# A change to a kernel

A Trainium2 kernel in raw Bass. Each change is traced through the code before it is run; then its result is given, and at the end why.

## The inputs

The reference program's inputs, by name, type and shape:

~~~text
x: float32 [32, 64, 256]
ctx_2048: float32 [32, 64, 256]
g_xattn: float32 [1]
g_ffn: float32 [1]
L0_xattn_gamma: float32 []
L0_ffn_router_weight: float32 [16, 256]
L0_ffn_router_bias: float32 [16]
L0_ffn_gate_up_proj: float32 [16, 256, 512]
L0_ffn_gate_up_proj_bias: float32 [16, 512]
L0_ffn_down_proj: float32 [16, 256, 256]
L0_ffn_down_proj_bias: float32 [16, 256]
~~~

## The kernel

This version passes the check below. Parts that the changes do not touch are left out, as marked.

~~~python
from contextlib import ExitStack
import concourse.bass as bass
from concourse import mybir
F32 = mybir.dt.float32
BF16 = mybir.dt.bfloat16
U32 = mybir.dt.uint32
I32 = mybir.dt.int32
ALU = mybir.AluOpType
ACT = mybir.ActivationFunctionType
AX = mybir.AxisListType
IndexOnAxis = bass.IndirectOffsetOnAxis
P = 128
EPS = 1e-5
ALPHA = 1.702
LIMIT = 7.0
HEADS = 8
TOPK = 4
MROW = 96
MB_PARTS = 3
def flamingo_gated_kernel(nc, x, ctx_in, g_xattn, g_ffn, gamma, router_w, router_b,
                          gate_up, gate_up_b, down, down_b, out):
    NB, CH, L = x.shape
    DH = CH // HEADS
    E, H, F2 = gate_up.shape
    D = F2 // 2
    TOK = NB * CH
    NT = TOK // P
    PAIRS = 2 * HEADS
    HC = H // P
    SCALE = float(DH) ** -0.5
    NPROD = 6
    STK = NPROD * DH
    REGION = P + TOK
    ROWS = E * REGION + P
    YSLOTS = 12
    PW = H + E
    MT = (TOK * TOPK - E) // P + E
    MWORDS = (MT + 5) // 4
    SKIP = 2 * TOK * TOPK
# ... lines 40 to 43 left out
    stacks = nc.dram_tensor("stacks", [NT, 2 * NPROD, P, L], BF16, kind="Internal").ap()
    att_raw = nc.dram_tensor("att_raw", [NB * 2, P, L], F32, kind="Internal").ap()
    rden_dram = nc.dram_tensor("rden_dram", [NB * HEADS, L], F32, kind="Internal").ap()
    xd = nc.dram_tensor("xd", [ROWS, PW], F32, kind="Internal").ap()
    yd = nc.dram_tensor("yd", [TOPK * TOK, H], F32, kind="Internal").ap()
    with ExitStack() as stack:
        def sb(name, shape, dt):
            return stack.enter_context(nc.sbuf_tensor(name, shape, dt))
        def sem(name):
            return stack.enter_context(nc.semaphore(name))
        bank = [stack.enter_context(nc.psum_tensor(f"bank{i}", [P, 512], F32)) for i in range(8)]
        S1, ST = bank[0:2], bank[2:4]
        PV, MVB, HB, RB = bank[4:8]
        GU, XTB, ATB, YB = bank[0:2], bank[2], bank[3], bank[4:6]
        wgu = sb("wgu", [P, E, HC, F2], F32)
        wdn = sb("wdn", [P, E, HC, H], F32)
        xs = sb("xs", [P, NT, L], F32)
# ... lines 61 to 70 left out
        qf = work[:, 5632:5888]
# ... lines 72 to 76 left out
        ysb = work[:, o:o + 4 * H].rearrange("p (s f) -> p s f", s=4)
        o += 4 * H
        xT = work[:, o:o + 2 * H].rearrange("p (s f) -> p s f", s=2)
        o += 2 * H
        actT = work[:, o:o + 2 * D].rearrange("p (s f) -> p s f", s=2)
        o += 2 * D
        gub = work[:, o:o + 2 * F2].rearrange("p (s f two) -> p s f two", s=2, two=2)
        o += 2 * F2
        glu = work[:, o:o + 2 * D].rearrange("p (s f) -> p s f", s=2)
        o += 2 * D
        act = work[:, o:o + 2 * D].rearrange("p (s f) -> p s f", s=2)
        assert o + 2 * D <= 7680
        yk = area[:].rearrange("p (s k f) -> p s k f", s=YSLOTS, k=TOPK)
        st1 = sb("st1", [P, 6], F32)
        mv1 = sb("mv1", [P, 2, 2], F32)
        rs1 = sb("rs1", [P, 2, 2], F32)
        st2 = sb("st2", [P, 6], F32)
        mv2 = sb("mv2", [P, 2, 2], F32)
        rs2 = sb("rs2", [P, 2, 2], F32)
        mx = sb("mx", [P, 2, PAIRS], F32)
        mrem = sb("mrem", [P, 2, PAIRS], F32)
        mpart = sb("mpart", [P, 2, MB_PARTS, PAIRS], BF16)
        mT = sb("mT", [MB_PARTS * PAIRS, 2, P], BF16)
        nat = sb("nat", [P, 2, L], F32)
        den = sb("den", [P, 2, 32], F32)
        rden = sb("rden", [P, 2, 32], F32)
        rdb = sb("rdb", [P, L], F32)
        pay = sb("pay", [P, 2, PW], F32)
        hT = sb("hT", [P, HC, P], F32)
        zpay = sb("zpay", [P, PW], F32)
        wr = sb("wr", [P, HC, E], F32)
        wr_nat = sb("wr_nat", [E, H], F32)
        br = sb("br", [P, E], F32)
        lg = sb("lg", [P, E], F32)
# ... lines 111 to 124 left out
        minus_half = sb("minus_half", [P, 1], F32)
        ident = sb("ident", [P, P], F32)
        identb = sb("identb", [P, P], BF16)
        before = sb("before", [P, P], BF16)
# ... lines 129 to 137 left out
        cnt, tiles_of, ends, begins, base, started, done, held = (sb(n, [P, E], F32) for n in
            ("cnt", "tiles_of", "ends", "begins", "base", "started", "done", "held"))
        cnti = sb("cnti", [P, 2, E], I32)
        sums = work[:, 4096:4096 + E * E].rearrange("p (a e) -> p a e", a=E)
        ntab = sb("ntab", [P, 4], F32)
        etab = sb("etab", [1, 4 * MWORDS + 2], F32)
        word = sb("word", [1, MWORDS], F32)
        tab_row = sb("tab_row", [1, MT], I32)
        tab_word = sb("tab_word", [1, MWORDS], I32)
        idxc = sb("idxc", [P, 4], U32)
        names = """passed x_in small_in w_in bias_in consts gates_ready wr_T wr_ready
            stats1 var1 var2 rstd1 q_ready k1_ready q1_ready kr_ready rem_ready k2_ready q2_ready split_ready stats1_link
            scores scores_T max_ready exp_ready pv_ready mpart_ready mpart_link m_T m_T_copied
            v_T v_T_copied o_copied rden_ready x1_ready x1_link stats2 stats2_link rstd2 h_ready h_T
            h_T_copied logits route_link route1 ranks route2 scattered counts table_link tile_rows_ready tile_rows_T table_ready stacks_set half_set zpay_set late_link late_consts
            x_T x_T_copied gu_ready act_T act_T_copied y_ready y_copied biased gate_ready sig_ready act_link
            act_ready dest_ready wts_link wts_ready exp_w fin_ready rd_out zero_in x_in_next x_in_late setup_link sum_link pow_link""".split()
        S = {n: sem(n) for n in names}
        parts_out = [sem(f"parts_out{i}") for i in range(2)]
        stk_in = [sem(f"stk_in{i}") for i in range(4)]
        mrow_in = [sem(f"mrow_in{i}") for i in range(4)]
        cs_in = [sem(f"cs_in{i}") for i in range(2)]
        cv_in = [sem(f"cv_in{i}") for i in range(2)]
        o_out = sem("o_out")
        nat_in = [sem(f"nat_in{i}") for i in range(2)]
        rdb_in = sem("rdb_in")
        sc_out = [sem(f"sc_out{i}") for i in range(2)]
        xt_in = [sem(f"xt_in{i}") for i in range(4)]
        y_out = [sem(f"y_out{i}") for i in range(4)]
        yk_in = [sem(f"yk_in{i}") for i in range(YSLOTS)]
        fin_out = sem("fin_out")
        class Step:
            def __init__(self, half, odd):
                self.half, self.odd, self.loop = half, odd, not isinstance(half, int)
            def on(self, lag):
                return self.loop or 0 <= 2 * self.half + self.odd - lag < NT
            def tile(self, lag):
                a, odd = divmod(self.odd - lag, 2)
                return 2 * self.half + 2 * a + odd, self.half + a, odd
            def least(self, v, small):
                return self.loop or v >= small
        LAST = NT + 5
        def steps(eng, body):
            for t in range(-2, 6):
                body(Step(t // 2, t % 2))
            with eng.Fori(3, 7) as half:
                body(Step(half, 0))
                body(Step(half, 1))
            for t in range(14, LAST):
                body(Step(t // 2, t % 2))
        def wait(eng, step, s, v):
            if step.least(v, 1):
                eng.wait_ge(s, v)
        def settle(eng):
            eng.sem_inc(S["passed"], 1)
        def chain(eng, s, per, u):
            count = [0]
            def link(ins):
                count[0] += 1
                assert count[0] <= per
                ins.then_inc(s, 1)
                eng.wait_ge(s, u * per + count[0])
            return link
        def chunk_loop(eng, body):
            for i in range(-1, 4):
                body(i // 4, i % 4)
            last = (MT - 1) // 4
            with eng.Fori(1, last) as quarter:
                for r in range(4):
                    body(quarter, r)
            for i in range(4 * last, MT + 2):
                body(i // 4, i % 4)
        def etile(quarter, r, lag):
            a, slot = divmod(r - lag, 4)
            i = 4 * quarter + 4 * a + slot
            return i, quarter + a, slot, (not isinstance(i, int)) or 0 <= i < MT
        def tile_rows(rows, u):
            return rows[bass.ds(P * u, P)].rearrange("(a d) l -> d a l", d=DH)
        def experts_of(eng, quarter):
            held_word = eng.value_load(tab_word[0:1, bass.ds(quarter, 1)], min_val=0, max_val=2 ** 24 - 1)
            return lambda k: (held_word >> (4 * (k + 2))) & (E - 1)
        block = stack.enter_context(nc.Block())
        @block.sync
        def _(sp):
            sp.dma_start(xs[:, 0], tile_rows(x_rows, 0)).then_inc(S["x_in"], 16)
            sp.dma_start(cs[:, 0], tile_rows(ctx_rows, 0)).then_inc(cs_in[0], 16)
            sp.dma_start(xs[:, 1], tile_rows(x_rows, 1)).then_inc(S["x_in"], 16)
            for t in (2, 3):
                sp.dma_start(xs[:, t], tile_rows(x_rows, t)).then_inc(S["x_in_next"], 16)
            sp.dma_start(gates[:, 0:1], g_xattn.rearrange("(a b) -> a b", a=1).to_broadcast([P, 1])).then_inc(S["small_in"], 16)
            sp.dma_start(gates[:, 1:2], g_ffn.rearrange("(a b) -> a b", a=1).to_broadcast([P, 1])).then_inc(S["small_in"], 16)
# ... lines 229 to 231 left out
            def stack_read(s, u, uh, r, b):
                sp.wait_ge(parts_out[r], 48 * (uh + 1))
                settle(sp)
                wait(sp, s, S["scores_T"], PAIRS * (u - 2) + HEADS * (b + 1))
                settle(sp)
                src = stacks[bass.ds(u, 1)].rearrange("o (two i) (d a) l -> (o i d) two a l", two=2, a=PAIRS)
                slot = 2 * r + b
                sp.dma_start(stk[0:STK, slot], src[:, :, HEADS * b:HEADS * (b + 1)]).then_inc(stk_in[slot], 16)
            def bias_load(to, rows, four):
                some = slice(4 * four, 4 * four + 4)
                sp.dma_start(to[:, some], rows[some].unsqueeze(0).to_broadcast([P, 4, rows.shape[1]])).then_inc(S["bias_in"], 16)
            def slot_bias(slot):
                sp.wait_ge(S["scores_T"], HEADS * (2 * NT - 3 + slot))
                bias_load(bias_gu, gate_up_b, slot)
            def body(s):
                t = None if s.loop else 2 * s.half + s.odd
                if s.on(3):
                    u, uh, r = s.tile(3)
# ... lines 250 to 253 left out
                if s.on(0):
                    stack_read(s, *s.tile(0), 1)
                if t == 0:
                    for v in range(4, NT):
                        sp.dma_start(xs[:, v], tile_rows(x_rows, v)).then_inc(S["x_in_late"], 16)
                if s.on(-2) and (s.loop or t > -2):
                    u, uh, r = s.tile(-2)
# ... lines 261 to 265 left out
                if s.on(-1):
                    u, uh, r = s.tile(-1)
# ... lines 268 to 278 left out
                if s.on(3):
                    u, uh, r = s.tile(3)
# ... lines 281 to 286 left out
                if s.on(2):
                    u, uh, r = s.tile(2)
# ... lines 289 to 293 left out
                    sp.dma_start(den[:, r], src[DH].rearrange("a (s i) -> a s i", s=8)).then_inc(nat_in[r], 16)
                    wait(sp, s, S["x1_ready"], u - 1)
                    settle(sp)
                    sp.dma_start(nat[:, r], src[0:DH]).then_inc(nat_in[r], 16)
                if t == NT + 2:
                    slot_bias(3)
                if s.on(-1):
                    if t == -1:
                        sp.wait_ge(S["stacks_set"], 2)
                    stack_read(s, *s.tile(-1), 0)
                if t == NT:
                    bias_load(bias_dn, down_b, 0)
                if s.on(0):
                    expert = s.tile(0)[0]
# ... lines 308 to 313 left out
                if t in range(4):
                    sp.wait_ge(S["zpay_set"], 1)
                    to = xd[4 * t * REGION:4 * (t + 1) * REGION].rearrange("(e r) f -> r e f", e=4)
                    sp.dma_start(to[0:P], zpay[:].unsqueeze(1).to_broadcast([P, 4, PW])).then_inc(S["zero_in"], 16)
                if t == 4:
                    sp.dma_start(xd[E * REGION:ROWS], zpay[:]).then_inc(S["zero_in"], 16)
                if t == NT - 2:
                    bias_load(bias_dn, down_b, 1)
# ... lines 322 to 327 left out
            sp.wait_ge(S["tile_rows_ready"], 1)
            sp.wait_ge(S["zero_in"], 16 * (E // 4 + 1))
            for r in range(2):
                sp.wait_ge(sc_out[r], 16 * TOPK * NT // 2)
            def expert_loads(quarter, r):
                i, iq, slot, on = etile(quarter, r, -1)
                if on:
                    if not isinstance(iq, int) or iq >= 1:
                        sp.wait_ge(S["x_T"], i - 3)
                        sp.wait_ge(S["dest_ready"], i - 3)
                    row = sp.value_load(tab_row[0:1, bass.ds(i, 1)], min_val=0, max_val=ROWS - P)
                    sp.dma_start(xt[:, slot], xd[bass.ds(row, P)]).then_inc(xt_in[slot], 16)
# ... lines 340 to 345 left out
            for u in range(NT):
                sp.wait_ge(S["fin_ready"], u + 1)
                if u + YSLOTS < NT:
                    sp.dma_start(yk[:, u], yv[u + YSLOTS]).then_inc(yk_in[u], 16)
                sp.dma_start(tile_rows(out_rows, u), xs[:, u]).then_inc(fin_out, 16)
            sp.wait_ge(fin_out, 16 * NT)
        @block.gpsimd
        def _(pool):
            nc.gpsimd.memset(minus_half[:], -0.5).then_inc(S["half_set"], 1)
            pool.wait_ge(S["half_set"], 1)
            nc.gpsimd.memset(stk[:, :, 0].bitcast(F32), 0.0).then_inc(S["stacks_set"], 1)
            nc.gpsimd.memset(zpay[:, 0:H], 0.0)
            nc.gpsimd.memset(zpay[:, H:PW].bitcast(U32), SKIP).then_inc(S["zpay_set"], 1)
            def constants():
# ... lines 360 to 369 left out
                nc.gpsimd.iota(iota_i[:, 0], pattern=[[0, TOPK], [1, E]], base=0, channel_multiplier=0)
                nc.gpsimd.iota(iota_i[:, 1], pattern=[[TOK, TOPK], [0, E]], base=0, channel_multiplier=0)
                nc.gpsimd.iota(iota_i[:, 2], pattern=[[0, TOPK], [REGION, E]], base=P, channel_multiplier=0)
                link(nc.gpsimd.iota(tok_i[:], pattern=[[P, NT]], base=0, channel_multiplier=1))
                nc.gpsimd.tensor_copy(iota_f[:], iota_i[:])
                link(nc.gpsimd.tensor_copy(tok_f[:], tok_i[:]))
                nc.gpsimd.tensor_copy(tok_f[:], tok_f[:]).then_inc(S["consts"], 1)
                pool.wait_ge(S["consts"], 1)
                nc.gpsimd.memset(etab[:], 0.0)
                nc.gpsimd.memset(upto[:], 1.0)
                nc.gpsimd.tensor_scalar(minus_row[:], tok_f[:, 0:1], float(-P), float(-P), ALU.mult, ALU.add)
                nc.gpsimd.tensor_copy(tile_no[:], tok_f[:, 0:1]).then_inc(S["late_link"], 1)
                pool.wait_ge(S["late_link"], 1)
                nc.gpsimd.affine_select(out=upto[:], in_=upto[:], compare_op=ALU.is_ge, fill=0.0, base=0,
                                        pattern=[[1, E], [-1, E]], channel_multiplier=0).then_inc(S["late_consts"], 1)
            def rstd(rs, u, r, got, done):
                pool.wait_ge(got, u + 1)
                settle(pool)
                nc.gpsimd.tensor_tensor(rs[:, r, 1:2], rs[:, r, 0:1], minus_half[:], ALU.pow).then_inc(done, 1)
            def max_parts(s, b):
                n = 2 * s.tile(0)[0] + b
                b = b % 2
                pool.wait_ge(S["max_ready"], HEADS * (n + 1))
                link = chain(pool, S["mpart_link"], 3, n)
                wait(pool, s, S["m_T"], n - 1)
                settle(pool)
                link(nc.gpsimd.tensor_copy(mpart[:, b, 0], mx[:, b]))
                link(nc.gpsimd.tensor_tensor(mrem[:, b], mx[:, b], mpart[:, b, 0], ALU.subtract))
                settle(pool)
                link(nc.gpsimd.tensor_copy(mpart[:, b, 1], mrem[:, b]))
                nc.gpsimd.tensor_tensor(mpart[:, b, 2], mrem[:, b], mpart[:, b, 1], ALU.subtract).then_inc(S["mpart_ready"], 1)
            def scatter_rows(s, choices):
                u, uh, r = s.tile(5)
                pool.wait_ge(S["route2"], u + 1)
                settle(pool)
                for k in choices:
                    nc.gpsimd.indirect_dma_start(out=xd, out_offset=IndexOnAxis(slots[:, r, k:k + 1], 0),
                                                 in_=pay[:, r], in_offset=None).then_inc(sc_out[r], 16)
            def body(s):
                t = None if s.loop else 2 * s.half + s.odd
                tail = not s.loop and t > NT
                if t == -1:
                    constants()
                if s.on(1):
                    max_parts(s, -1)
                if s.on(4):
                    u, uh, r = s.tile(4)
                    rstd(rs2, u, r, S["var2"], S["rstd2"])
                if s.on(5):
                    scatter_rows(s, range(TOPK) if tail else (0,))
                if s.on(-2):
                    u, uh, r = s.tile(-2)
                    pool.wait_ge(S["k1_ready"], u + 1)
                    nc.gpsimd.tensor_tensor(kr[:], cs[:, r], parts[:, r, K1], ALU.subtract).then_inc(S["kr_ready"], 1)
                    rstd(rs1, u, r, S["var1"], S["rstd1"])
                if s.on(0):
                    max_parts(s, 0)
                if s.on(3):
                    u, uh, r = s.tile(3)
                    pool.wait_ge(nat_in[r], 32 * (uh + 1))
                    pool.wait_ge(rdb_in, 16 * (u + 1))
                    link = chain(pool, S["x1_link"], 1, u)
                    link(nc.gpsimd.tensor_tensor(nat[:, r], nat[:, r], rdb[:], ALU.mult))
                    nc.gpsimd.tensor_tensor(xs[:, u], xs[:, u], nat[:, r], ALU.add).then_inc(S["x1_ready"], 1)
                if s.on(-2):
                    u, uh, r = s.tile(-2)
                    pool.wait_ge(S["q1_ready"], u + 1)
                    nc.gpsimd.tensor_tensor(qf[:], qf[:], parts[:, r, Q1], ALU.subtract).then_inc(S["rem_ready"], 1)
                if s.on(5) and not tail:
                    scatter_rows(s, (1,))
                if s.on(-2):
                    u, uh, r = s.tile(-2)
                    pool.wait_ge(S["k2_ready"], u + 1)
                    nc.gpsimd.tensor_tensor(parts[:, r, K3], kr[:], parts[:, r, K2], ALU.subtract)
                    pool.wait_ge(S["q2_ready"], u + 1)
                    nc.gpsimd.tensor_tensor(parts[:, r, Q3], qf[:], parts[:, r, Q2], ALU.subtract).then_inc(S["split_ready"], 1)
                if s.on(5) and not tail:
                    scatter_rows(s, (2, 3))
            steps(pool, body)
            def scatter(quarter, r):
                i, iq, slot, on = etile(quarter, r, 2)
                if on:
                    pool.wait_ge(S["y_copied"], i + 1)
                    settle(pool)
                    nc.gpsimd.indirect_dma_start(out=yd, out_offset=IndexOnAxis(idxc[:, slot:slot + 1], 0),
                                                 in_=ysb[:, slot], in_offset=None, bounds_check=TOPK * TOK - 1,
                                                 oob_is_err=False).then_inc(y_out[slot], 16)
            chunk_loop(pool, scatter)
        @block.scalar
        def _(act_e):
            def body(s):
# ... lines 461 to 466 left out
                for b in range(2):
                    for j in range(HEADS):
                        if s.on(1):
                            u = s.tile(1)[0]
                            n = PAIRS * u + HEADS * b + j
                            act_e.wait_ge(S["scores_T"], n + 1)
                            wait(act_e, s, S["pv_ready"], 2 * (2 * u + b - 1) + j // 4 + 1)
                            nc.scalar.activation(prob[:, j], ST[j % 2][:], ACT.Exp, scale=SCALE).then_inc(S["exp_ready"], 1)
                        at = HEADS * b + j
                        if s.on(-2):
                            u, uh, r = s.tile(-2)
                            if at == 5:
                                act_e.wait_ge(cs_in[r], 16 * (uh + 1))
                                wait(act_e, s, parts_out[r], 48 * uh)
                                wait(act_e, s, S["split_ready"], u)
                                nc.scalar.copy(parts[:, r, K1], cs[:, r]).then_inc(S["k1_ready"], 1)
                            if at == 10:
                                act_e.wait_ge(S["q_ready"], u + 1)
                                nc.scalar.copy(parts[:, r, Q1], qf[:]).then_inc(S["q1_ready"], 1)
                            if at == 9:
                                act_e.wait_ge(S["kr_ready"], u + 1)
                                nc.scalar.copy(parts[:, r, K2], kr[:]).then_inc(S["k2_ready"], 1)
                            if at == 13:
                                act_e.wait_ge(S["rem_ready"], u + 1)
                                nc.scalar.copy(parts[:, r, Q2], qf[:]).then_inc(S["q2_ready"], 1)
                        if at == 8 and s.on(0):
                            t, th, r = s.tile(0)
                            act_e.wait_ge(S["v_T"], t + 1)
                            wait(act_e, s, S["pv_ready"], 4 * (t - 1))
                            nc.scalar.copy(vt[:, r, :, :, 0:DH],
                                           HB[:, 0:2 * P].rearrange("p (c j v) -> p c j v", c=2, j=PAIRS)).then_inc(S["v_T_copied"], 1)
                        if j == 3 and (s.on(0) if b else s.on(1)):
                            n = 2 * s.tile(0)[0] + b - 1
                            rm = (b - 1) % 2
                            slot = (2 * s.odd + b - 1) % 4
                            act_e.wait_ge(S["m_T"], n + 1)
                            wait(act_e, s, mrow_in[(slot - 2) % 4], 16 * ((s.half if 2 * s.odd + b - 1 >= 0 else s.half - 1) + (1 if slot >= 2 else 0)))
                            nc.scalar.copy(mT[:, rm], MVB[0:MB_PARTS * PAIRS, 0:P // 2].bitcast(BF16)).then_inc(S["m_T_copied"], 1)
                        if j == 3 and (s.on(1) if b else s.on(2)):
                            n = 2 * s.tile(0)[0] + b - 3
                            act_e.wait_ge(S["pv_ready"], 2 * (n + 1))
                            wait(act_e, s, o_out, 16 * n)
                            nc.scalar.copy(osb[:], PV[:]).then_inc(S["o_copied"], 1)
                        if j == 4:
                            if s.on(0) if b else s.on(1):
                                n = 2 * s.tile(0)[0] + b - 1
# ... lines 513 to 515 left out
                            if s.on(1) if b else s.on(2):
                                n = 2 * s.tile(0)[0] + b - 3
# ... lines 518 to 520 left out
                        if at == 7 and s.on(4):
                            u = s.tile(4)[0]
                            act_e.wait_ge(S["h_T"], u + 1)
                            wait(act_e, s, S["logits"], u)
                            nc.scalar.copy(hT[:], HB[:, 2 * P:4 * P].rearrange("p (c q) -> p c q", c=HC)).then_inc(S["h_T_copied"], 1)
            steps(act_e, body)
            act_e.wait_ge(S["wts_link"], 1)
            nc.scalar.activation(wts[:], wts[:], ACT.Exp).then_inc(S["exp_w"], 1)
            def expert_act(quarter, r):
                i, iq, slot, on = etile(quarter, r, -1)
# ... lines 531 to 536 left out
                if on:
                    act_e.wait_ge(S["gate_ready"], i + 1)
                    if not isinstance(i, int) or i >= 2:
                        act_e.wait_ge(S["act_ready"], i - 1)
                    nc.scalar.activation(glu[:, slot % 2], gub[:, slot % 2, :, 0], ACT.Sigmoid, scale=ALPHA).then_inc(S["sig_ready"], 1)
                i, iq, slot, on = etile(quarter, r, 1)
                if on:
# ... lines 544 to 549 left out
        def _(dve):
            nc.vector.memset(PV[:], 0.0)
            def route(s, at):
                u, uh, r = s.tile(4)
                if s.on(4):
                    done = 10 * u
                    if at == 10:
                        dve.wait_ge(S["logits"], u + 1)
                        nc.vector.tensor_tensor(lg[:], RB[:, 0:E], br[:], ALU.add).then_inc(S["route_link"], 1)
                    if at == 11:
                        dve.wait_ge(S["route_link"], done + 1)
                        settle(dve)
                        nc.vector.max(best[:], lg[:]).then_inc(S["route_link"], 1)
                    if at == 12:
                        dve.wait_ge(S["route_link"], done + 2)
                        nc.vector.tensor_copy(top[:, bass.ds(u, 1)], best[:].unsqueeze(1))
                        nc.vector.max_index(tidx[:], best[:], lg[:]).then_inc(S["route_link"], 1)
                        dve.wait_ge(S["route_link"], done + 3)
                        nc.vector.tensor_copy(tidf[:], tidx[:, 0:TOPK]).then_inc(S["route_link"], 1)
                    if at == 13:
                        dve.wait_ge(S["route_link"], done + 4)
                        nc.vector.tensor_tensor(hot[:], e_iota, tidf[:].unsqueeze(2).to_broadcast([P, TOPK, E]),
                                                ALU.is_equal).then_inc(S["route_link"], 1)
                    if at == 14:
                        dve.wait_ge(S["route_link"], done + 5)
                        with nc.allow_low_precision("counts up to 16"):
                            nc.vector.tensor_reduce(pick[:, r], hot[:].rearrange("p k e -> p e k"), AX.X, ALU.add).then_inc(S["route_link"], 1)
                        nc.vector.tensor_tensor(tmp[:], hot[:], k_base, ALU.mult).then_inc(S["route_link"], 1)
                    if at == 15:
                        dve.wait_ge(S["route_link"], done + 7)
                        nc.vector.tensor_tensor(seen[:, 1 - r], seen[:, r], pick[:, r], ALU.add).then_inc(S["route1"], 1)
                        nc.vector.tensor_reduce(dst[:], tmp[:].rearrange("p k e -> p e k"), AX.X, ALU.add).then_inc(S["route_link"], 1)
                u, uh, r = s.tile(5)
                if s.on(5):
                    done = 10 * u + 8
                    if at == 0:
                        dve.wait_ge(S["route_link"], done)
                        settle(dve)
                        nc.vector.tensor_scalar(pay[:, r, H:PW].bitcast(U32), dst[:], tok_f[:, bass.ds(u, 1)], None, ALU.add)
                    if at == 2:
                        dve.wait_ge(S["ranks"], u + 1)
                        nc.vector.tensor_tensor(slot_base[:], RB[:, E:2 * E], e_region, ALU.add).then_inc(S["route_link"], 1)
                    if at == 3:
                        dve.wait_ge(S["route_link"], done + 1)
                        nc.vector.tensor_tensor(tmp[:], hot[:], slot_base[:].unsqueeze(1).to_broadcast([P, TOPK, E]),
                                                ALU.mult).then_inc(S["route_link"], 1)
                    if at == 4:
                        dve.wait_ge(S["route_link"], done + 2)
                        with nc.allow_low_precision("whole numbers under 2 ** 24"):
                            nc.vector.tensor_reduce(slots[:, r], tmp[:], AX.X, ALU.add).then_inc(S["route2"], 1)
            def body(s):
                if not s.loop and 2 * s.half + s.odd == -1:
                    nc.vector.memset(stk[:, :, 1].bitcast(U32), 0xBF80BF80).then_inc(S["stacks_set"], 1)
                if not s.loop and 2 * s.half + s.odd == 1:
                    dve.wait_ge(S["consts"], 1)
                    dve.wait_ge(S["gates_ready"], 1)
                    nc.vector.tensor_tensor(gates[:, 2:3], gates[:, 0:1], gates[:, 2:3], ALU.mult).then_inc(S["gates_ready"], 1)
                    dve.wait_ge(S["gates_ready"], 2)
                for at in range(PAIRS):
                    b, j = divmod(at, HEADS)
                    if s.on(0):
                        t = s.tile(0)[0]
                        dve.wait_ge(S["scores"], PAIRS * t + at + 1)
                        if j == 0:
                            wait(dve, s, S["mpart_ready"], 2 * t + b - 1)
                        nc.vector.tensor_reduce(mx[:, b, 2 * j:2 * j + 2], S1[j % 2][:].rearrange("p (c l) -> p c l", c=2),
                                                AX.X, ALU.max).then_inc(S["max_ready"], 1)
                    if s.on(4) and at == 0:
                        u, uh, r = s.tile(4)
                        dve.wait_ge(S["x1_ready"], u + 1)
                        nc.vector.bn_stats(st2[:], xs[:, u]).then_inc(S["stats2_link"], 1)
                    if s.on(4) and at == 1:
                        u, uh, r = s.tile(4)
                        dve.wait_ge(S["stats2_link"], u + 1)
                        settle(dve)
                        nc.vector.bn_aggr(mv2[:, r], st2[:]).then_inc(S["stats2"], 1)
                    if s.on(-2) and at == 5:
                        u, uh, r = s.tile(-2)
                        if s.loop or u >= 4:
                            dve.wait_ge(S["x_in_late"], 16 * (NT - 4))
                        elif u >= 2:
                            dve.wait_ge(S["x_in_next"], 32)
                        else:
                            dve.wait_ge(S["x_in"], 32)
                        nc.vector.bn_stats(st1[:], xs[:, u]).then_inc(S["stats1_link"], 1)
                    if s.on(-2) and at == 6:
                        u, uh, r = s.tile(-2)
                        dve.wait_ge(S["stats1_link"], u + 1)
                        settle(dve)
                        nc.vector.bn_aggr(mv1[:, r], st1[:]).then_inc(S["stats1"], 1)
                    if s.on(4) and at == 2:
                        u, uh, r = s.tile(4)
                        dve.wait_ge(S["stats2"], u + 1)
                        nc.vector.tensor_scalar(rs2[:, r, 0:1], mv2[:, r, 1:2], EPS, None, ALU.add).then_inc(S["var2"], 1)
                    if s.on(-2) and at == 7:
                        u, uh, r = s.tile(-2)
                        dve.wait_ge(S["stats1"], u + 1)
                        nc.vector.tensor_scalar(rs1[:, r, 0:1], mv1[:, r, 1:2], EPS, None, ALU.add).then_inc(S["var1"], 1)
                    if s.on(4) and at == 4:
                        u, uh, r = s.tile(4)
                        dve.wait_ge(S["rstd2"], u + 1)
                        wait(dve, s, sc_out[r], 16 * TOPK * uh)
                        nc.vector.tensor_scalar(pay[:, r, 0:H], xs[:, u], mv2[:, r, 0:1], rs2[:, r, 1:2],
                                                ALU.subtract, ALU.mult).then_inc(S["h_ready"], 1)
                    if s.on(-2) and at == 9:
                        u, uh, r = s.tile(-2)
                        dve.wait_ge(S["rstd1"], u + 1)
                        wait(dve, s, S["split_ready"], u)
                        nc.vector.tensor_scalar(qf[:], xs[:, u], mv1[:, r, 0:1], rs1[:, r, 1:2],
                                                ALU.subtract, ALU.mult).then_inc(S["q_ready"], 1)
                    if s.on(2) and at == 13:
                        u, uh, r = s.tile(2)
                        dve.wait_ge(nat_in[r], 32 * (uh + 1))
                        wait(dve, s, S["rd_out"], 16 * (u - 1))
                        nc.vector.reciprocal(rden[:, r], den[:, r]).then_inc(S["pow_link"], 1)
                    if s.on(2) and at == 14:
                        u, uh, r = s.tile(2)
                        dve.wait_ge(S["pow_link"], u + 1)
                        nc.vector.tensor_scalar(rden[:, r], rden[:, r], gates[:, 2:3], None, ALU.mult).then_inc(S["rden_ready"], 1)
                    route(s, at)
            steps(dve, body)
            link = chain(dve, S["table_link"], 21, 0)
            dve.wait_ge(S["counts"], 1)
            dve.wait_ge(S["late_consts"], 1)
            link(nc.vector.tensor_copy(cnt[:], RB[:, 0:E]))
# ... lines 675 to 694 left out
            def tile_of_word(k):
                return etab[:, k:k + 4 * (MWORDS - 1) + 1:4]
            link(nc.vector.scalar_tensor_tensor(word[:], tile_of_word(5), 16.0, tile_of_word(4), ALU.mult, ALU.add))
            for k in (3, 2, 1):
                link(nc.vector.scalar_tensor_tensor(word[:], word[:], 16.0, tile_of_word(k), ALU.mult, ALU.add))
            nc.vector.scalar_tensor_tensor(tab_word[:], word[:], 16.0, tile_of_word(0), ALU.mult, ALU.add).then_inc(S["table_ready"], 1)
            wlink = chain(dve, S["wts_link"], 4, 0)
            wlink(nc.vector.tensor_tensor(wts[:], top[:, :, 0:TOPK], top[:, :, 0:1].to_broadcast([P, NT, TOPK]), ALU.subtract))
            dve.wait_ge(S["exp_w"], 1)
            wlink(nc.vector.tensor_reduce(wsum[:], wts[:], AX.X, ALU.add))
            wlink(nc.vector.reciprocal(wsum[:], wsum[:]))
            wlink(nc.vector.tensor_scalar(wsum[:], wsum[:], gates[:, 1:2], None, ALU.mult))
            nc.vector.tensor_tensor(wts[:], wts[:], wsum[:].unsqueeze(2).to_broadcast([P, NT, TOPK]), ALU.mult).then_inc(S["wts_ready"], 1)
            dve.wait_ge(S["table_ready"], 1)
            dve.wait_ge(S["bias_in"], 128)
            turn = {}
            def expert_dve(quarter, r):
# ... lines 712 to 715 left out
                if on:
                    e = turn["expert"](r)
                    dve.wait_ge(xt_in[slot], 16 * (iq + 1))
                    if not isinstance(i, int) or i >= 4:
                        dve.wait_ge(y_out[slot], 16 * iq)
                    nc.vector.tensor_copy(idxc[:, slot:slot + 1], xt[:, slot, bass.ds(e + H, 1)].bitcast(U32)).then_inc(S["dest_ready"], 1)
                    dve.wait_ge(S["gu_ready"], i + 1)
                    link = chain(dve, S["act_link"], 2, i)
# ... lines 724 to 734 left out
                if on:
                    dve.wait_ge(S["sig_ready"], i + 1)
                    link(nc.vector.tensor_tensor(glu[:, slot % 2], gate, glu[:, slot % 2], ALU.mult))
                    if not isinstance(i, int) or i >= 2:
                        dve.wait_ge(S["act_T"], i - 1)
                    nc.vector.scalar_tensor_tensor(act[:, slot % 2], up, 1.0, glu[:, slot % 2], ALU.add, ALU.mult).then_inc(S["act_ready"], 1)
            chunk_loop(dve, expert_dve)
            for u in range(0, NT, 2):
                for k in range(TOPK):
                    for v in (u, u + 1):
                        if k == 0:
                            dve.wait_ge(yk_in[v % YSLOTS], 16 * (v // YSLOTS + 1))
                        else:
                            dve.wait_ge(S["sum_link"], 3 * u + 2 * (k - 1) + (v - u) + 1)
                        ins = nc.vector.scalar_tensor_tensor(xs[:, v], yk[:, v % YSLOTS, k], wts[:, v, k:k + 1],
                                                             xs[:, v], ALU.mult, ALU.add)
                        ins.then_inc(S["sum_link"] if k < TOPK - 1 else S["fin_ready"], 1)
        @block.tensor
        def _(pe):
# ... lines 754 to 759 left out
            def value_product(s, n, lag, b, quad, c):
                u, uh, r = s.tile(lag)
                if c == 0:
                    pe.wait_ge(S["exp_ready"], HEADS * n + 4 * quad + 4)
                    if quad == 0:
                        wait(pe, s, S["o_copied"], n)
                        pe.wait_ge(S["v_T_copied"], u + 1)
                for jj in range(4):
# ... lines 768 to 773 left out
            def body(s):
                t = s.tile(0)[0]
                for at in range(PAIRS):
                    b, j = divmod(at, HEADS)
                    if s.on(1):
                        u, uh, r = s.tile(1)
                        slot = 2 * r + b
                        n = PAIRS * u + at
                        if j == 0:
                            pe.wait_ge(mrow_in[slot], 16 * (uh + 1))
                        wait(pe, s, S["exp_ready"], n - 1)
                        for c in range(2):
                            ins = nc.tensor.matmul(ST[j % 2][:, c * L:(c + 1) * L],
# ... lines 787 to 789 left out
                    if s.on(0):
                        t, th, r = s.tile(0)
                        slot = 2 * r + b
                        if j == 0:
                            pe.wait_ge(stk_in[slot], 16 * (th + 1))
                        wait(pe, s, S["max_ready"], PAIRS * t + at - 1)
                        for c in range(2):
                            ins = nc.tensor.matmul(S1[j % 2][:, c * L:(c + 1) * L],
# ... lines 798 to 800 left out
                    if at == 0 and s.on(5):
                        u, uh, r = s.tile(5)
                        pe.wait_ge(S["route1"], u + 1)
                        nc.tensor.matmul(RB[:, E:2 * E], before[:], pick[:, r], start=True, stop=False)
                        nc.tensor.matmul(RB[:, E:2 * E], ones[:], seen[:, r], start=False, stop=True).then_inc(S["ranks"], 1)
                    if at == 4 and s.on(0):
                        t, th, r = s.tile(0)
                        pe.wait_ge(cv_in[r], 16 * (th + 1))
                        wait(pe, s, S["v_T_copied"], t)
                        for c in range(2):
                            ins = nc.tensor.transpose(HB[:, c * P:(c + 1) * P], cv[:, r, c * P:(c + 1) * P], ident[:])
                        ins.then_inc(S["v_T"], 1)
                    if j == 3 and (s.on(0) if b else s.on(1)):
                        n = 2 * t + b - 1
                        pe.wait_ge(S["mpart_ready"], n + 1)
                        wait(pe, s, S["m_T_copied"], n)
                        settle(pe)
                        nc.tensor.transpose(MVB[0:MB_PARTS * PAIRS, 0:P // 2].bitcast(BF16),
                                            mpart[:, (b - 1) % 2].rearrange("p s j -> p (s j)"),
                                            identb[:]).then_inc(S["m_T"], 1)
                    if at == 6 and s.on(4):
                        u, uh, r = s.tile(4)
                        pe.wait_ge(S["h_ready"], u + 1)
                        wait(pe, s, S["h_T_copied"], u)
                        for c in range(HC):
                            ins = nc.tensor.transpose(HB[:, (2 + c) * P:(3 + c) * P], pay[:, r, c * P:(c + 1) * P], ident[:])
                        ins.then_inc(S["h_T"], 1)
                    if at == 9 and s.on(4):
                        u = s.tile(4)[0]
                        pe.wait_ge(S["h_T_copied"], u + 1)
                        wait(pe, s, S["route1"], u)
                        for c in range(HC):
                            ins = nc.tensor.matmul(RB[:, 0:E], hT[:, c], wr[:, c], start=(c == 0), stop=(c == HC - 1))
                        ins.then_inc(S["logits"], 1)
                    if j in (1, 2):
                        lag = 1 if b else 2
                        if s.on(lag):
                            value_product(s, 2 * t + b - 3, lag, (b - 3) % 2, 1, j - 1)
                    if j in (5, 6) and s.on(1):
                        value_product(s, 2 * t + b - 2, 1, b, 0, j - 5)
            steps(pe, body)
            pe.wait_ge(S["route2"], NT)
            nc.tensor.matmul(RB[:, 0:E], ones[:], seen[:, NT % 2], start=True, stop=True).then_inc(S["counts"], 1)
            pe.wait_ge(S["tile_rows_T"], 1)
            nc.tensor.transpose(MVB[0:1, 0:MT], ntab[0:MT, 2:3], ident[0:MT, 0:MT])
            nc.tensor.transpose(MVB[0:1, P:P + MT], ntab[0:MT, 3:4], ident[0:MT, 0:MT]).then_inc(S["tile_rows_T"], 1)
            pe.wait_ge(S["table_ready"], 1)
            pe.wait_ge(S["w_in"], 32 * E)
            turn = {}
            def expert_pe(quarter, r):
# ... lines 851 to 881 left out
                if on:
                    pe.wait_ge(S["act_ready"], i + 1)
                    if not isinstance(i, int) or i >= 1:
                        pe.wait_ge(S["act_T_copied"], i)
# ... lines 886 to 889 left out
_INS = ["x", "ctx_2048", "g_xattn", "g_ffn", "L0_xattn_gamma", "L0_ffn_router_weight", "L0_ffn_router_bias",
        "L0_ffn_gate_up_proj", "L0_ffn_gate_up_proj_bias", "L0_ffn_down_proj", "L0_ffn_down_proj_bias"]
def kernel(**inputs):
# ... lines 893 to 897 left out
    for name in _INS:
# ... lines 899 to 902 left out
        args.append(nc.dram_tensor(f"in_{name}", a.shape, mybir.dt.from_np(a.dtype), kind="ExternalInput").ap())
    out = nc.dram_tensor("out_x", inputs["x"].shape, F32, kind="ExternalOutput").ap()
# ... lines 905 to 908 left out
~~~

## The check

Each version is built for the chip and then run in the instruction-level simulator with its race detector on. The run must end, and the outputs must be finite and agree with the reference within bounds. A version can fail by a data race, a semaphore race, a deadlock, NaN or inf, wrong values, a read of memory that it has not written, or a refusal by the build. The simulator fills memory that was never written with NaN and refuses most reads of bytes that still belong to an earlier tile. The race detector takes semaphore waits and drains, with what follows from them, as order. Queue order serves between TensorE's matmuls and transposes, except in the row-tile case below; on another engine it does not order a compute instruction's write after an earlier compute instruction's read, whatever the distance. It also counts as data races, when nothing orders them, two engines on one PSUM bank and 32-partition quadrant, reads included; two matmuls from different row tiles of one tiling mode into one bank and quadrant; and two Pool instructions in which different Q7 cores both read or both write the same 16 partitions, the cores being counted from each operand's start partition. A wait on an engine's compute instruction covers its earlier compute instructions. Most reads of SBUF or PSUM bytes last written under another tensor's name are refused, padding included.

## Change 1, to the kernel above

~~~diff
--- before.py
+++ after.py
@@ -89,10 +89,10 @@
         yk = area[:].rearrange("p (s k f) -> p s k f", s=YSLOTS, k=TOPK)
         st1 = sb("st1", [P, 6], F32)
         mv1 = sb("mv1", [P, 2, 2], F32)
-        rs1 = sb("rs1", [P, 2, 2], F32)
+        rs1 = sb("rs1", [P, 2, 3], F32)
         st2 = sb("st2", [P, 6], F32)
         mv2 = sb("mv2", [P, 2, 2], F32)
-        rs2 = sb("rs2", [P, 2, 2], F32)
+        rs2 = sb("rs2", [P, 2, 3], F32)
         mx = sb("mx", [P, 2, PAIRS], F32)
         mrem = sb("mrem", [P, 2, PAIRS], F32)
         mpart = sb("mpart", [P, 2, MB_PARTS, PAIRS], BF16)
@@ -151,7 +151,7 @@
             v_T v_T_copied o_copied rden_ready x1_ready x1_link stats2 stats2_link rstd2 h_ready h_T
             h_T_copied logits route_link route1 ranks route2 scattered counts table_link tile_rows_ready tile_rows_T table_ready stacks_set half_set zpay_set late_link late_consts
             x_T x_T_copied gu_ready act_T act_T_copied y_ready y_copied biased gate_ready sig_ready act_link
-            act_ready dest_ready wts_link wts_ready exp_w fin_ready rd_out zero_in x_in_next x_in_late setup_link sum_link pow_link""".split()
+            act_ready dest_ready wts_link wts_ready exp_w fin_ready rd_out zero_in x_in_next x_in_late setup_link sum_link pow_link rstd1_link rstd2_link""".split()
         S = {n: sem(n) for n in names}
         parts_out = [sem(f"parts_out{i}") for i in range(2)]
         stk_in = [sem(f"stk_in{i}") for i in range(4)]
@@ -382,10 +382,12 @@
                 pool.wait_ge(S["late_link"], 1)
                 nc.gpsimd.affine_select(out=upto[:], in_=upto[:], compare_op=ALU.is_ge, fill=0.0, base=0,
                                         pattern=[[1, E], [-1, E]], channel_multiplier=0).then_inc(S["late_consts"], 1)
-            def rstd(rs, u, r, got, done):
+            def rstd(rs, mv, u, r, got, link, done):
                 pool.wait_ge(got, u + 1)
                 settle(pool)
-                nc.gpsimd.tensor_tensor(rs[:, r, 1:2], rs[:, r, 0:1], minus_half[:], ALU.pow).then_inc(done, 1)
+                nc.gpsimd.tensor_tensor(rs[:, r, 1:2], rs[:, r, 0:1], minus_half[:], ALU.pow).then_inc(link, 1)
+                pool.wait_ge(link, u + 1)
+                nc.gpsimd.tensor_scalar(rs[:, r, 2:3], mv[:, r, 0:1], rs[:, r, 1:2], -1.0, ALU.mult, ALU.mult).then_inc(done, 1)
             def max_parts(s, b):
                 n = 2 * s.tile(0)[0] + b
                 b = b % 2
@@ -414,14 +416,14 @@
                     max_parts(s, -1)
                 if s.on(4):
                     u, uh, r = s.tile(4)
-                    rstd(rs2, u, r, S["var2"], S["rstd2"])
+                    rstd(rs2, mv2, u, r, S["var2"], S["rstd2_link"], S["rstd2"])
                 if s.on(5):
                     scatter_rows(s, range(TOPK) if tail else (0,))
                 if s.on(-2):
                     u, uh, r = s.tile(-2)
                     pool.wait_ge(S["k1_ready"], u + 1)
                     nc.gpsimd.tensor_tensor(kr[:], cs[:, r], parts[:, r, K1], ALU.subtract).then_inc(S["kr_ready"], 1)
-                    rstd(rs1, u, r, S["var1"], S["rstd1"])
+                    rstd(rs1, mv1, u, r, S["var1"], S["rstd1_link"], S["rstd1"])
                 if s.on(0):
                     max_parts(s, 0)
                 if s.on(3):
@@ -480,6 +482,11 @@
                                 wait(act_e, s, parts_out[r], 48 * uh)
                                 wait(act_e, s, S["split_ready"], u)
                                 nc.scalar.copy(parts[:, r, K1], cs[:, r]).then_inc(S["k1_ready"], 1)
+                            if at == 9:
+                                act_e.wait_ge(S["rstd1"], u + 1)
+                                wait(act_e, s, S["split_ready"], u)
+                                nc.scalar.activation(qf[:], xs[:, u], ACT.Identity, scale=rs1[:, r, 1:2],
+                                                     bias=rs1[:, r, 2:3]).then_inc(S["q_ready"], 1)
                             if at == 10:
                                 act_e.wait_ge(S["q_ready"], u + 1)
                                 nc.scalar.copy(parts[:, r, Q1], qf[:]).then_inc(S["q1_ready"], 1)
@@ -489,6 +496,12 @@
                             if at == 13:
                                 act_e.wait_ge(S["rem_ready"], u + 1)
                                 nc.scalar.copy(parts[:, r, Q2], qf[:]).then_inc(S["q2_ready"], 1)
+                        if at == 4 and s.on(4):
+                            u, uh, r = s.tile(4)
+                            act_e.wait_ge(S["rstd2"], u + 1)
+                            wait(act_e, s, sc_out[r], 16 * TOPK * uh)
+                            nc.scalar.activation(pay[:, r, 0:H], xs[:, u], ACT.Identity, scale=rs2[:, r, 1:2],
+                                                 bias=rs2[:, r, 2:3]).then_inc(S["h_ready"], 1)
                         if at == 8 and s.on(0):
                             t, th, r = s.tile(0)
                             act_e.wait_ge(S["v_T"], t + 1)
@@ -645,18 +658,6 @@
                         u, uh, r = s.tile(-2)
                         dve.wait_ge(S["stats1"], u + 1)
                         nc.vector.tensor_scalar(rs1[:, r, 0:1], mv1[:, r, 1:2], EPS, None, ALU.add).then_inc(S["var1"], 1)
-                    if s.on(4) and at == 4:
-                        u, uh, r = s.tile(4)
-                        dve.wait_ge(S["rstd2"], u + 1)
-                        wait(dve, s, sc_out[r], 16 * TOPK * uh)
-                        nc.vector.tensor_scalar(pay[:, r, 0:H], xs[:, u], mv2[:, r, 0:1], rs2[:, r, 1:2],
-                                                ALU.subtract, ALU.mult).then_inc(S["h_ready"], 1)
-                    if s.on(-2) and at == 9:
-                        u, uh, r = s.tile(-2)
-                        dve.wait_ge(S["rstd1"], u + 1)
-                        wait(dve, s, S["split_ready"], u)
-                        nc.vector.tensor_scalar(qf[:], xs[:, u], mv1[:, r, 0:1], rs1[:, r, 1:2],
-                                                ALU.subtract, ALU.mult).then_inc(S["q_ready"], 1)
                     if s.on(2) and at == 13:
                         u, uh, r = s.tile(2)
                         dve.wait_ge(nat_in[r], 32 * (uh + 1))
~~~

### Trace

1. The hunks, in order.
- `rs1` and `rs2` grow from `[P, 2, 2]` to `[P, 2, 3]`: 8 more bytes per partition each, with a new column 2.
- Two semaphores, `rstd1_link` and `rstd2_link`, join `names`.
- `rstd` on Pool takes `mv` and `link`: `pow` now increments `link`, Pool waits on it, and a new `tensor_scalar` writes `rs[:, r, 2:3]` and increments `done`.
- Both calls of `rstd` pass `mv2`/`mv1` and the links.
- ACT gains a write of `qf` at `at == 9` for tile t+2, reading `xs[:, u]` and `rs1` columns 1 and 2, incrementing `q_ready`.
- ACT gains a write of `pay[:, r, 0:H]` at `at == 4` for tile t-4, reading `rs2`, incrementing `h_ready`.
- DVE loses both normalising instructions and the waits on `rstd2`, `sc_out[r]`, `rstd1` and `split_ready`.

2. Declarations. `names` counts 9+13+9+11+17+11+13 = 83, now 85; the lists and single names add 41, giving 126. The Trainium skill's overview page gives 256 semaphores per core, of which some are reserved, and the two fit. The 16 bytes of SBUF growth are small.

3. Arithmetic and operands. The old result was (x - mean) * rstd. The new bias is `mv[:, r, 0:1]` times `rs[:, r, 1:2]` times -1.0, and ACT computes x * rstd + bias. The Trainium skill's ScalarE page gives `func(scale * in + bias)` with `[128,1]` pointer operands for both, in fp32. Every operand is fp32 in SBUF. The results differ only by rounding; a near tie in the router could in principle flip, but nothing printed makes one likely. Column 2 is written before ACT's wait on `rstd1` or `rstd2` passes, so it is never read unwritten.

4. The Pool pair. `tensor_scalar` reads column 1 just written by `pow`. `pool.wait_ge(link, u + 1)` stands between: for tile 0 the link reaches 1, for tile 7 it reaches 8, one increment per tile. The read-after-write is ordered. `mv` was written by `bn_aggr`; the `got` wait is on `var1`/`var2`, whose DVE instruction waited for `stats1`/`stats2`. Closed.

5. Does DVE now overwrite `mv1[:, r]` or `rs1[:, r, 0:1]` before Pool has read them? At step t, `at == 6`, DVE writes `mv1` for u = t+2; Pool's last read of that half was for tile t. DVE has waited by then for `S["scores"], PAIRS * t + at + 1`. PE issues that score after `stk_in`, and `stack_read` waits for `parts_out[r]` of tile t, which carries all the parts. The lines that send parts out are among those left out of `body`; the parts of a tile are complete only at `split_ready`, which Pool raises after `rstd1` of that tile, and ACT's Q1 copy, one of those parts, itself follows `q_ready` and thus `rstd1`. At t = 0 this covers tile 0 before `mv1[:, 0]` is rewritten for tile 2, although the `mpart_ready` wait is skipped there. In the middle, t = 6, `mpart_ready` at 11 also covers Pool's step 4. Tiles in this branch need t+2 < NT, so `s.on(0)` always holds when t is not negative. Closed.

6. The same for `mv2` and `rs2`, including the tail. DVE at step t waits for `x1_ready` of tile u = t-4. Pool raises it near the end of its step t-1, after `rstd2` of tile t-5 and therefore of t-6, the previous user of the half. In the tail, t = NT to NT+3, `s.on(4)` still brings that wait, so no dependence on scores remains. Closed by `dve.wait_ge(S["x1_ready"], u + 1)`.

7. Does Pool overwrite columns 1 and 2 while ACT, or its own earlier `tensor_scalar`, still reads them? For `rs1`, Pool waits for `k1_ready` of u before `rstd`. ACT's K1 copy at `at == 5` of step t follows the activations of earlier steps, and those had waited for `rstd1`; a wait on an engine's compute instruction covers its earlier compute instructions. For `rs2` at tile t-4, Pool at step t-1 ran `scatter_rows` for tile t-6, which waited for `route2`. That comes after `logits`, `h_T_copied`, `h_T` and `h_ready` of t-6, so ACT's read is over and `rstd2` of t-6 as well. In tail steps `range(TOPK)` still contains that wait. Closed.

8. `pay`. ACT waits `sc_out[r]` at `16 * TOPK * uh`. For u = 0 it is skipped; for u = 2 it is 64, the four scatters of tile 0; for the last tile it covers every earlier tile of that half. PE's transpose of tile u-2 was followed by ACT's own wait on `h_T`. DVE still writes `pay[:, r, H:PW]` and later `slots[:, r]` without its own wait on `sc_out`. Are these ordered after the scatter of u-2? DVE waited for `logits` of u at `at == 10` of the preceding step; that follows `h_ready` of u, which follows ACT's `sc_out` wait. The removed direct wait survives through this chain.

9. `qf` and `xs`. ACT overwrites `qf` after `split_ready` reaches u, so Pool's Q3 read of tile u-1 is done; ACT's Q2 read of it preceded `q2_ready`, which Pool waited on. The Q1 copy waits `q_ready`. The input load of `xs[:, u]` reaches ACT through `rstd1`, `var1`, `stats1` and the `x_in` waits. Pool's later addition into `xs` follows its wait on `q1_ready`. ACT's second read follows `x1_ready` through `rstd2`. DVE's final sums follow all `logits`, hence all `h_ready`. Closed.

10. Can the new ACT waits close a cycle? At step t, ACT's `at == 4` wait needs Pool's `rstd2`, which needs DVE at 2 and `max_parts(s, -1)` of the previous tile's maxima, and all scatters of t-6, which lie in Pool's step t-1. PE needs that `h_ready` only at 6, and PE's score at 5 needs ACT's exponentials only through 3. The block precedes the `j == 4` lines left out, whose rows PE first uses at 8. ACT's `at == 9` wait needs K1 at 5 on ACT, DVE at 7 and `route2` from DVE at 4; PE supplies those scores with exponentials through 5. PE at 11 needs the exponential at 9, which is issued before this wait.

11. First and last trips. At t = -2, ACT at 9 needs DVE's `bn_stats` on tile 0 and Pool's `rstd`; `minus_half` was awaited before. At t = 1, DVE waits for `gates_ready`; its producing line is left out, but ACT's Q1 copy in each step already waited for DVE's output of that step, so the new wait asks nothing later. In the tail, ACT at t waits on scatters from Pool step t-1, which rest on DVE step t-1. No cycle.

12. Forecast: no fault follows from the printed lines. The riskiest accesses are DVE's rewrite of `pay[:, r, H:PW]` and `slots` after losing its own `sc_out` wait, closed by `dve.wait_ge(S["logits"], u + 1)`, and Pool's new read of `mv1`, closed by the chain from `split_ready` to `scores`. A pass is expected, with a small remainder for rounding and for the lines left out.

Verdict before the run: it passes the check (chance of passing: 88 in 100).

### Result

The version failed with a data race.

~~~text
PsumBankConflict: PSUM bank conflict (core 0): PE WRITE(bank7) and the earlier DVE READ(bank7) both use PSUM bank 7, partitions 0-31, and nothing orders them: the earlier instruction is DVE instruction #540 and engine PE is only synchronized with DVE instructions through #539.
Prior Instruction I-3826 : DVE TensorTensor wait:S[ranks]>=12 out=[dt.float32@slot_base_set:[[16, 128], [1, 16]]] in=[dt.float32@bank7_set+16:[[512, 128], [1, 16]], dt.float32@iota_f_set+128:[[192, 128], [1, 16]]] op=AluOpType.add  update:S[route_link]++1
Current Instruction I-6403 :  PE Matmult wait:S[route1]>=12 out=[dt.float32@bank7_set:[[512, 128], [1, 16]]] in=[dt.float32@wr_set:[[32, 128], [1, 16]], dt.float32@hT_set:[[256, 128], [1, 128]]] start_tensor_calc=True stop_tensor_calc=False tile_size=(128, 128) tile_position=(0, 0) 
~~~

## Trying a fix

The message sets PE's logits matmul into `RB[:, 0:E]` (bank 7, its wait `route1` >= 12, so tile 12 at t = 16) against DVE's `slot_base` read of `RB[:, E:2 * E]` (its wait `ranks` >= 12, tile 11, same step at 2). `h_ready` used to come from DVE at 4, after that read. The change moved it to ACT, whose chain reaches back only to DVE's `var2` instruction, issued just before the read: #539 against #540. While `s.on(0)` holds, PE's `max_ready` wait covers the read; from t = NT, here 16, it is gone, and `route1` at u dates from the step before. PE can await the read's own increment: `route_link` rises ten per tile, so tile u-1's read makes it 10(u-1)+9 = 10u-1. That wait also implies `route1` at u and replaces it. Restoring `h_ready` to DVE would undo the change.

~~~diff
--- before.py
+++ after.py
@@ -830,5 +830,5 @@
                         u = s.tile(4)[0]
                         pe.wait_ge(S["h_T_copied"], u + 1)
-                        wait(pe, s, S["route1"], u)
+                        wait(pe, s, S["route_link"], 10 * u - 1)
                         for c in range(HC):
                             ins = nc.tensor.matmul(RB[:, 0:E], hT[:, c], wr[:, c], start=(c == 0), stop=(c == HC - 1))
~~~

The wait puts the logits matmul after DVE's `slot_base` read in every step; tile 0 gives -1 and is skipped. It needs DVE at 2, which needs only PE's `ranks` matmul at 0 and earlier scores, so no cycle. The next `route_link` increment follows DVE's own wait for 10u-1, so it does not race. The other printed PE writes to `RB` wait for `route1` at u + 1 or `route2`. A second hidden conflict in left-out lines remains the risk. Chance of passing: 88 in 100.

The patched version passed the check.

The run confirms the cure: PE now waits for the instruction that reads bank 7, though the patched version was not run on a chip. Nothing of the change is given up, and scores already forced this order before the tail. The same wait before the `h_T` transposes would also serve. The forecast's "needs only PE's `ranks` matmul at 0 and earlier scores" is false: DVE at 0 also waits on Pool's `x1_ready`. The chain from `var2` to `h_ready` already required that, so no cycle follows.

## Why change 1 failed

The deciding rule is in the check and on the Trainium skill's PSUM page: two engines on one bank and quadrant conflict even at different columns, and the hardware neither arbitrates nor stalls. Before the change, DVE raised `h_ready` at `at == 4`, after its read, so `pe.wait_ge(S["h_ready"], u + 1)` protected the logits. On a chip an overlap would raise `PSUM_COLLISION` and could corrupt the read; how often it would occur was not measured.

The trace in hindsight. No step visited `RB`. Step 8 treated the moved `h_ready` only as a carrier of the `sc_out` wait, and step 12's conclusion that "no fault follows from the printed lines" is false. The engine behind `h_ready` was taken to matter only to the buffers of the moved instructions.

The printed code answers it: PE reaches `nc.tensor.matmul(RB[:, 0:E], hT[:, c], wr[:, c], ...)` through `h_ready`, `h_T` and `h_T_copied`. Listing the DVE instructions between `var2` and the removed `at == 4` block shows the read of `RB[:, E:2 * E]` at `at == 2`. Following PE's other waits into step NT would have shown that none covers it. Step 6 walked the tail for `mv2` and `rs2`, and step 11 for cycles; neither asked which of PE's orders vanish with the scores.

The step 2 count of 126 semaphores recounts correctly, and the orders claimed in steps 4 to 9 do not touch this pair.

To carry over. When an instruction that raises a semaphore moves to another engine, list the old engine's earlier instructions which that semaphore silently covered, PSUM reads included, and check each against the later accesses of every engine that relies on the semaphore, directly or through a chain. Repeat this in the tail steps, where other covering waits no longer run.
